# A change to a kernel

A Trainium2 kernel in raw Bass. Each change is traced through the code before it is run; then its result is given, and at the end why.

## The inputs

From the reference program:

~~~python
kernel_name = 'mk_prb_d1_jaxref_r8_197b30'
_drawn_inputs = setup_inputs
def setup_inputs(seed: int=0):
    np.random.seed(seed)
    _w = jnp.asarray
    def _L0_attn_setup():
        import jax, jax.numpy as jnp
        import numpy as np
        import math
        HIDDEN = 128
        HEADS = 16
        HEAD_DIM = HIDDEN // HEADS
        key = jax.random.key(seed)
        ks = jax.random.split(key, 7)
        B, S = (2, 256)
        scale = 1.0 / math.sqrt(HIDDEN)
        return {'x': jax.random.normal(ks[0], (B, S, HIDDEN), dtype=jnp.float32), 'Wq': jax.random.normal(ks[1], (HIDDEN, HIDDEN), dtype=jnp.float32) * scale, 'Wk': jax.random.normal(ks[2], (HIDDEN, HIDDEN), dtype=jnp.float32) * scale, 'Wv': jax.random.normal(ks[3], (HIDDEN, HIDDEN), dtype=jnp.float32) * scale, 'Wo': jax.random.normal(ks[4], (HIDDEN, HIDDEN), dtype=jnp.float32) * scale, 'quantum_phase': jax.random.normal(ks[5], (HEADS, HEAD_DIM), dtype=jnp.float32), 'quantum_amplitude': jnp.ones((HEADS, HEAD_DIM), dtype=jnp.float32)}
    _L0_attn_in = _L0_attn_setup()
    def _L0_ffn_setup():
        import jax, jax.numpy as jnp
        import numpy as np
        TOP_K = 2
        key = jax.random.key(seed)
        k1, k2, k3, k4 = jax.random.split(key, 4)
        B, S, H, F, E = (2, 256, 128, 352, 8)
        hidden_states = jax.random.normal(k1, (B, S, H), dtype=jnp.float32)
        wqkv = jax.random.normal(k2, (3 * E, H), dtype=jnp.float32) * 0.02
        w1 = jax.random.normal(k3, (E, 2 * F, H), dtype=jnp.float32) * 0.02
        w2 = jax.random.normal(k4, (E, H, F), dtype=jnp.float32) * 0.02
        return {'hidden_states': hidden_states, 'wqkv': wqkv, 'w1': w1, 'w2': w2}
    _L0_ffn_in = _L0_ffn_setup()
    _d = {'L0_attn_x': _L0_attn_in['x'], 'L0_attn_Wq': _L0_attn_in['Wq'], 'L0_attn_Wk': _L0_attn_in['Wk'], 'L0_attn_Wv': _L0_attn_in['Wv'], 'L0_attn_Wo': _L0_attn_in['Wo'], 'L0_attn_quantum_phase': _L0_attn_in['quantum_phase'], 'L0_attn_quantum_amplitude': _L0_attn_in['quantum_amplitude'], 'L0_ffn_wqkv': _L0_ffn_in['wqkv'], 'L0_ffn_w1': _L0_ffn_in['w1'], 'L0_ffn_w2': _L0_ffn_in['w2']}
    _x0 = _d['L0_attn_x']
    _d['L0_attn_x'] = jax.random.normal(jax.random.fold_in(jax.random.key(seed), 1), (1, 2048, 128), dtype=_x0.dtype)
    del _x0
    return _d
def setup_inputs(seed=0):
    import zlib
    import numpy as np
    out = dict(_drawn_inputs(seed))
    spreads = {'L0_attn_quantum_amplitude': (1.0, 0.6)}
    factors = {'L0_attn_Wq': 3.564,
     'L0_attn_Wk': 3.18,
     'L0_attn_quantum_phase': 3.175,
     'L0_ffn_wqkv': 8.0,
     'L0_ffn_w1': 8.0,
     'L0_ffn_w2': 8.0}
    for name, (base, spread) in spreads.items():
        noise = np.random.default_rng([zlib.crc32(name.encode()), seed]).standard_normal(out[name].shape)
        drawn = base * np.exp(spread * noise) if base else spread * noise
        out[name] = jnp.asarray(drawn.astype(out[name].dtype))
    for name, factor in factors.items():
        out[name] = (out[name] * factor).astype(out[name].dtype)
    return out
~~~

## The kernel

This version passes the check below. Parts that the changes do not touch are left out, as marked.

~~~python
from contextlib import ExitStack
import numpy as np
import concourse.bass as bass
from concourse import mybir
F32 = mybir.dt.float32
BF16 = mybir.dt.bfloat16
F16 = mybir.dt.float16
ALU = mybir.AluOpType
ACT = mybir.ActivationFunctionType
AX = mybir.AxisListType.X
P = 128
S = 2048
DM = 128
H = 16
D = 8
E = 8
F = 352
NT = S // P
CW = 512
NC = S // CW
# ... lines 21 to 26 left out
FP = NF * P
WITH_PLACE = DM + 4
ROWS = 2 * D
KQ = 1 + 3 * ROWS
HALF = S // 2
LARGE_GROUP, SMALL_GROUP = 3, 2
RING = LARGE_GROUP + SMALL_GROUP
PROBS = 3 * RING
PER_HEAD = NT * NC
SCORE_TILES = H * PER_HEAD
QUADS = PER_HEAD // NC
HALVES = 2
HW = CW // HALVES
SCORE_GROUPS = 2 * (SCORE_TILES // RING) + -(-(SCORE_TILES % RING) // LARGE_GROUP)
ROUNDS = -(-SCORE_TILES // RING)
SIDE_BANK = 5
FIRST_BANKS = (4, SIDE_BANK)
O_BANKS = (6, 7)
EXACT = 2
PLAIN = H - EXACT
JOBS = EXACT * NT * 2
FIRST_JOB_HEAD = 4
JOBS_A_HEAD = 8
JOB_QUAD = 4
PAIR_EXP_AT = 0
# ... lines 52 to 64 stand in the diff
ADD_AT = 12
ISQ8 = float(1.0 / np.sqrt(D))
TWO_PI = 2.0 * np.pi
PI_A = 6.28125
PI_B = float(np.float32(2.0 ** -20 * np.floor((TWO_PI - PI_A) * 2.0 ** 20)))
PI_C = float(TWO_PI - PI_A - PI_B)
ROUND = 12582912.0
# ... lines 72 to 78 stand in the diff
ROOT_STEPS = 2
LEAST = float(np.exp(-62.0))
MOST = 1e33
ONES = 3
STAGES = 4
OPERAND = 64.0
SHIFT_STEP = 2048.0
TO_SHIFT = OPERAND * OPERAND / SHIFT_STEP
ABOVE = 30.0 / ISQ8 * TO_SHIFT
def build(nc, x, Wq, Wk, Wv, Wo, phase, amp, wqkv, w1, w2, ident_in, desc_in, cs_in, sel_in, tri_in, below_in, count_in, heads_in, earlier_in, of_head_in, places_in, out):
    scratch = nc.dram_tensor("qk_parts", [2, H, 2, ROWS, S], F16, kind="Internal").ap()
    shift_rows = nc.dram_tensor("shift_rows", [H, S], F16, kind="Internal").ap()
    kept_x = nc.dram_tensor("kept_x", [P, S], F32, kind="Internal").ap()
    whole = nc.dram_tensor("whole_qk", [2, H, ROWS, S], F32, kind="Internal").ap()
    slots_x = nc.dram_tensor("slots_x", [GROUPS * GROUP * P, WITH_PLACE], F32, kind="Internal").ap()
    results = nc.dram_tensor("results", [2 * S + TILES * P, DM], F32, kind="Internal").ap()
    tiles_x = slots_x.rearrange("(n p) d -> p n d", p=P)
    results_v = results[0:2 * S, :].rearrange("(t p r) d -> p t r d", p=P, r=2)
    x_v = x.rearrange("a (t p) d -> p (a t) d", p=P)
    out_v = out.rearrange("a (t p) d -> p (a t) d", p=P)
    with ExitStack() as ctx:
        def sb(name, shape, dt):
            return ctx.enter_context(nc.sbuf_tensor(name, shape, dt))
        def sem(name):
            return ctx.enter_context(nc.semaphore(name))
        acc = sb("acc", [P, NT, DM], F32)
        xnT = sb("xnT", [P, S + 1], F32)
        big = sb("big", [P, 4, S], F32)
        whole_rotated = [big[:, i, :] for i in range(4)]
        probs = big[:].rearrange("p a n -> p (a n)").rearrange("p (a n) -> p a n", n=CW)
        store = sb("store", [P, 10 * S], F16)
        parts = store[:, 0:8 * S].rearrange("p (a b n) -> p a b n", a=4, b=2)
        attn = xnT[:, 0:S].rearrange("p (t d) -> p t d", d=DM)
# ... lines 112 to 114 left out
        staged = parts_f32[:, 0:STAGES * (2 * F + FP)].rearrange("p (a n) -> p a n", a=STAGES)
        w1_of = [staged[:, i, 0:2 * F] for i in range(STAGES)]
        w2_of = [staged[:, i, 2 * F:2 * F + FP].rearrange("p (f h) -> p f h", h=DM) for i in range(STAGES)]
        whole_x = parts_f32[:, 0:S]
        paired_x = parts_f32[:, 4 * S:5 * S]
        cs = sb("cs", [P, S], F32)
        hidT = cs[:, 0:2 * FP].rearrange("p (a f s) -> p a f s", a=2, f=NF)
        turned_gate = cs[:, 2 * FP:4 * FP].rearrange("p (a n) -> p a n", a=2)
        xg = cs[:, 4 * FP:4 * FP + 4 * DM].rearrange("p (a d) -> p a d", a=4)
# ... lines 124 to 148 left out
        wmat = sb("wmat", [P, 4, DM], F32)
# ... lines 150 to 158 left out
        mod_up = sb("mod_up", [P, 2], F32)
# ... lines 160 to 171 left out
        before = sb("before", [P, E, E], F32)
# ... lines 173 to 183 left out
        rotated = whole_rotated[0:2] + [second[:, i, :] for i in range(2)]
        squares = [big[:, 2 + i, 0:S // 2].bitcast(BF16) for i in range(2)]
        squares += [rotated[i][:, 0:S // 2].bitcast(BF16) for i in range(2, 4)]
# ... lines 187 to 196 left out
        osb = sb("osb", [P, CW], F32)
        osbT = sb("osbT", [P, CW], F32)
# ... lines 199 to 208 left out
        ps = ctx.enter_context(nc.psum_tensor("ps", [P, 8, CW], F32))
# ... lines 210 to 217 left out
        chosen_ready, rank_ps, slot_ready, owner_ready, zeros_ready, rows_ready, zeros_wr, scattered = (
            sem(n) for n in ("chosen_ready", "rank_ps", "slot_ready", "owner_ready", "zeros_ready", "rows_ready", "zeros_wr", "scattered"))
        norm_parts, kmean_ready = sem("norm_parts"), sem("kmean_ready")
        proj_ps, rot_ready, v_ps, v_ready, ones_ready = (sem(n) for n in ("proj_ps", "rot_ready", "v_ps", "v_ready", "ones_ready"))
# ... lines 222 to 236 left out
        staged_ld = [sem(f"staged_ld{i}") for i in range(STAGES)]
# ... lines 238 to 242 left out
        o_copied, o_turned, rden_ready, attn_ready = (sem(n) for n in ("o_copied", "o_turned", "rden_ready", "attn_ready"))
# ... lines 244 to 254 left out
        def first_of(g):
            return min(RING * (g // 2) + LARGE_GROUP * (g % 2), SCORE_TILES)
        def group_tiles(g):
            return range(first_of(g), first_of(g + 1))
        def bank_of(n):
            return n % RING
        def prob_of(n):
            return n % PROBS
        def tile_at(n):
            p, r = n // PER_HEAD, n % PER_HEAD
            s = r % 8
            return p, r // 8, s if s < NC else s - NC ^ 1, r % 2
        def tiles_of_quad(q):
            return range(NC * q, NC * q + NC)
        def groups_for(n):
            whole, rest = divmod(n, RING)
            return 2 * whole + -(-rest // LARGE_GROUP)
        def quads_for(n):
            return (n - 1) // NC + 1
        def job_in(half, k):
            r, i = k // NT, k % NT
            return r, i, half
        def near_keys(ap, i):
            first = (i - 2 + i % 2) // 2 % 4
            blocks = ap.rearrange("p (a n) -> p a n", n=2 * P)
            return blocks[:, 0::3, :] if first == 3 else blocks[:, first:first + 2, :]
        def jobs_before(p):
            return min(max(p - FIRST_JOB_HEAD, 0) * JOBS_A_HEAD, JOBS)
        def expert_step(r):
            m, step = divmod(r - EXPERTS_AT, ROUNDS_A_TILE)
            return (m, step) if 0 <= m <= TILES and step < 3 else (None, None)
        def result_round(m):
            return EXPERTS_AT + ROUNDS_A_TILE * (m + 1)
        def rounds():
            done, j, taken = 0, 0, [0, 0]
            for r in range(ROUNDS + 1):
                w = done // HALVES
                jobs, p = [], w // QUADS
                wanted = jobs_before(p + 1) - j if w % QUADS >= JOB_QUAD else 0
                half = (RING * r + 1) % 2
                for _ in range(min(wanted, 2 if wanted > (QUADS - w % QUADS) * NC // RING else 1)):
                    if taken[half] == JOBS // 2:
                        half = 1 - half
                    jobs.append((p, j, *job_in(half, taken[half])))
# ... lines 299 to 305 stand in the diff
        def quads_in(pieces):
            return [u // HALVES for u in pieces if u % HALVES == HALVES - 1]
        def groups_of_round(r):
            return range(2 * r, min(2 * r + 2, SCORE_GROUPS))
        def load_operands(eng, h, q, k, half, loaded):
            def one(ap):
                return ap.rearrange("o a r n -> (o a r) n")
            at = 64 * half
            cols = slice(HALF * half, HALF * half + HALF)
            eng.dma_start(q[at + 1:at + 1 + ROWS, :], one(scratch[0, bass.ds(h, 1), 0:1, :, :])).then_inc(loaded, 16)
            eng.dma_start(q[at + 1 + ROWS:at + KQ, :], one(scratch[0, bass.ds(h, 1), :, :, :])).then_inc(loaded, 16)
            eng.dma_start(k[at + 1:at + 1 + 2 * ROWS, :], one(scratch[1, bass.ds(h, 1), :, :, cols])).then_inc(loaded, 16)
            eng.dma_start(k[at + 1 + 2 * ROWS:at + KQ, :], one(scratch[1, bass.ds(h, 1), 0:1, :, cols])).then_inc(loaded, 16)
        def run_again(eng):
            eng.wait_ge(again_ready, 1)
            return eng.If(eng.value_load(again[0:1, 0:1], min_val=0, max_val=H * S) != 0)
        @block.sync
        def _(sp):
            for i in range(4):
                sp.dma_start(acc[:, 4 * i:4 * i + 4, :], x_v[:, 4 * i:4 * i + 4, :]).then_inc(x_in[i], 16)
            sp.dma_start(ident[:], ident_in).then_inc(ident_ld, 16)
            sp.dma_start(desc[:], desc_in).then_inc(const_ld, 16)
            sp.dma_start(sel[:], sel_in).then_inc(const_ld, 16)
            sp.dma_start(wqkv_sb[:], wqkv).then_inc(const_ld, 16)
            for i, w in enumerate((Wq, Wk, Wv, Wo)):
                sp.dma_start(wmat[:, i, :], w).then_inc(wmat_ld, 16)
            for dst, src in ((of_head, of_head_in), (heads, heads_in), (earlier, earlier_in)):
                sp.dma_start(dst[:], src).then_inc(head_ld, 16)
            sp.dma_start(cs[:], cs_in).then_inc(cs_ld, 16)
# ... lines 335 to 380 left out
            def stage_weights(m):
                if m == 0:
                    sp.wait_ge(owner_ready, 1)
                    sp.wait_ge(scratch_wr, 8 * 16)
                    sp.wait_ge(norm_parts, 4)
                    sp.wait_ge(v_ready, 4)
                after(sp, y_ready, m - STAGES + 1)
                e = sp.value_load(expert_of[0:1, m:m + 1], min_val=0, max_val=E - 1)
                k = m % STAGES
                sp.dma_start(w1_of[k], w1[bass.ds(e, 1), :, :].rearrange("o p f -> (o p) f")).then_inc(staged_ld[k], 16)
                sp.dma_start(w2_of[k], w2[bass.ds(e, 1), :, :, :].rearrange("o p f h -> (o p) f h")).then_inc(staged_ld[k], 16)
# ... lines 392 to 398 left out
            store_part(1, 1)
            store_shifts(0)
            sp.wait_ge(scratch_wr, 4 * 16)
            sp.wait_ge(rows_ready, 1)
            sp.wait_ge(order_ready, 1)
            h = sp.value_load(head_order[0:1, 0:1], min_val=0, max_val=H - 1)
            load_operands(sp, h, qa[0], ka[:, 0, :], 0, aug_ld[0])
            sp.wait_ge(shift_wr, 16)
            for half in range(2):
                load_shift(0, h, half)
            load_head(1)
            sp.wait_ge(wrap_ready, 1)
            sp.wait_ge(xt_ready, NC)
            sp.dma_start(kept_x, xnT[:, 0:S]).then_inc(x_kept, 16)
            for r, _, _ in rounds():
                m, step = expert_step(r)
                for p in range(2, PLAIN):
                    issued = groups_for(PER_HEAD * (p - 1))
                    if r == -(-issued // 2):
                        sp.wait_ge(score_ready, issued)
                        load_head(p)
                if r - 1 in PARTS_AT:
                    for part in range(2):
# ... lines 422 to 432 stand in the diff
                    sp.wait_ge(order_ready, 2)
                    for i in range(EXACT):
                        h = sp.value_load(head_order[0:1, PLAIN + i:PLAIN + i + 1], min_val=0, max_val=H - 1)
                        for half in range(2):
                            load_operands(sp, h, qe[:, i, :], ka[:, 2 + i, :], half, exact_ld)
                if step == 1 and m + STAGES - 1 < TILES:
                    stage_weights(m + STAGES - 1)
                if step == 1 and m % 2 == 1 and m // 2 + 2 < ROW_PAIRS:
                    load_rows(m // 2 + 2)
                if r == EXACT_AT:
                    load_exact_shifts()
            load_results()
            def attend_whole():
                sp.wait_ge(attn_ready, H)
                sp.dma_start(cs[:], cs_in).then_inc(whole_cs, 16)
                sp.wait_ge(fin_ready, 4)
                sp.dma_start(whole_x, kept_x).then_inc(whole_x_ld, 16)
                sp.wait_ge(w_rot, 16)
                for i in range(4):
                    g, which = i // 2, i % 2
                    for half in range(2):
                        sp.dma_start(whole[which, 8 * g:8 * g + 8, 8 * half:8 * half + 8, :].rearrange("h r n -> r h n"),
                                     whole_rotated[i][64 * half:64 * half + 64, :]).then_inc(whole_wr, 16)
# ... lines 456 to 470 left out
        def _(pool):
# ... lines 472 to 477 left out
            nc.gpsimd.tensor_tensor(squared_w[:], wmat[:, 0:2, :], wmat[:, 0:2, :], ALU.mult).then_inc(squared_ready, 1)
            for c in range(NC):
                if c < NC - 1:
# ... lines 481 to 483 left out
                nc.gpsimd.tensor_tensor(paired_x[:, CW * c:CW * c + CW], xnT[:, CW * c:CW * c + CW], xnT[:, CW * c + 1:CW * c + CW + 1],
# ... lines 485 to 503 left out
            pool.wait_ge(slot_ready, 1)
# ... lines 505 to 509 left out
            result_at = {RING * result_round(m) // NC + 1: m for m in range(TILES)}
            for w in range(SCATTER_AT, H * QUADS):
                i = w - SCATTER_AT
                if i < 2 * NT:
                    pool.wait_ge(pv_done, w * HALVES)
# ... lines 515 to 518 left out
                if w % QUADS == 0 and w // QUADS + 1 < H:
                    pool.wait_ge(pv_done, w * HALVES)
                    head_values(w // QUADS + 1)
# ... lines 522 to 524 left out
        def _(act):
# ... lines 526 to 533 left out
            for c in range(NC):
                act.wait_ge(xt_ps, c + 1)
                nc.scalar.copy(xnT[:, CW * c:CW * c + CW], ps[:, c % 2, :]).then_inc(xt_ready, 1)
            act.wait_ge(xt_ready, 1)
            nc.scalar.copy(xnT[:, S:S + 1], xnT[:, 0:1]).then_inc(wrap_ready, 1)
# ... lines 539 to 544 left out
            def high_part(i):
                act.wait_ge(rot_ready, 4 * (i + 1))
                nc.scalar.copy(parts[:, i, 0, :], rotated[i]).then_inc(hi_ready, 1)
# ... lines 548 to 571 left out
            def gate_of(m):
                act.wait_ge(a_ready, m + 1)
                after(act, hidT_ready, m - 1)
                nc.scalar.activation(turned_gate[:, m % 2, :], ps[:, SIDE_BANK, 0:FP], ACT.Tanh, scale=0.5).then_inc(gate_ready, 1)
            def weights(g):
                tiles = group_tiles(g)
                act.wait_ge(score_ready, g + 1)
                if tiles[-1] >= PROBS:
                    act.wait_ge(pv_done, quads_for(tiles[-1] - PROBS + 1) * HALVES)
# ... lines 581 to 583 left out
            def project(r):
                for q in range(4):
                    act.wait_ge(at_ps, 4 * r + q + 1)
                    nc.scalar.copy(attnT[:, 0:S].rearrange("p (c b j) -> p b c j", c=NC, j=32)[:, 4 * q:4 * q + 4, :, :],
                                   ps[:, q, :].rearrange("p (b c j) -> p b c j", b=4, c=NC)).then_inc(at_ready, 1)
# ... lines 589 to 601 left out
            with run_again(act):
                with act.Fori(0, H) as h:
                    for t in range(NT):
                        act.wait_ge(w_score, h * NT + (t + 1))
                        nc.scalar.activation(probs[:, 0:NC, :], ps[:, 0:NC, :], ACT.Exp, scale=ISQ8).then_inc(w_exp, 1)
                project(1)
        @block.vector
        def _(dve):
            chain = [0]
            def then(ins):
                chain[0] += 1
                ins.then_inc(dve_step, 1)
                dve.wait_ge(dve_step, chain[0])
            for t in range(NT):
                if t % 4 == 0:
                    dve.wait_ge(x_in[t // 4], 16)
                ins = nc.vector.bn_stats(stats[:, t, :], acc[:, t, :])
            then(ins)
            for t in range(NT):
                ins = nc.vector.bn_aggr(mv[:, t, :], stats[:, t, :])
            then(ins)
# ... lines 623 to 631 left out
            then(nc.vector.reciprocal(rstd[:], ve[:, 1, :]))
            then(nc.vector.tensor_tensor(ve[:, 2, :], rstd[:], rstd[:], ALU.mult))
            then(nc.vector.tensor_tensor(ve[:, 3, :], ve[:, 2, :], ve[:, 0, :], ALU.mult))
            then(nc.vector.tensor_scalar(ve[:, 2, :], ve[:, 3, :], -0.5, 1.5, ALU.mult, ALU.add))
            then(nc.vector.tensor_tensor(rstd[:], rstd[:], ve[:, 2, :], ALU.mult))
            for t in range(NT):
                nc.vector.tensor_scalar(xn[:, t, :], acc[:, t, :], mv[:, t, 0:1], rstd[:, t:t + 1],
                                        ALU.subtract, ALU.mult).then_inc(xn_ready, 1)
            dve.wait_ge(sin_ready, 1)
            then(nc.vector.tensor_tensor(ang[:, 6, :], ang[:, 5, :], ang[:, 5, :], ALU.mult))
            then(nc.vector.tensor_scalar(ang[:, 7, :], ang[:, 6, :], -2.0, 1.0, ALU.mult, ALU.add))
            then(nc.vector.tensor_tensor(mod[:], ang[:, 7, :], ang[:, 1, :], ALU.mult))
            then(nc.vector.tensor_scalar(mod_up[:], mod[:, 0:2], OPERAND, None, ALU.mult))
            dve.wait_ge(wmat_ld, 4 * 16)
            nc.vector.tensor_scalar(wo_mod[:], wmat[:, 3, :], mod[:, 2:3], float(1.0 / np.sqrt(2.0)), ALU.mult, ALU.mult).then_inc(wo_ready, 1)
            dve.wait_ge(cs_ld, 16)
            def rest(i):
                if i >= 2:
                    nc.vector.tensor_copy(parts[:, i, 0, :], rotated[i]).then_inc(hi_ready, 1)
                dve.wait_ge(hi_ready, i + 1)
                nc.vector.tensor_tensor(parts[:, i, 1, :], rotated[i], parts[:, i, 0, :], ALU.subtract).then_inc(parts_ready, 1)
            def rotate(n):
                i, c = n // NC, n % NC
# ... lines 655 to 660 stand in the diff
                                                    accum_out=square_sum[:, i:i + 1]))
                nc.vector.tensor_copy(square_kept[:, i - 2:i - 1], square_sum[:, i:i + 1]).then_inc(norm_parts, 1)
            def other_of_second():
                of_square = mean_square[:, :, HALF_HEADS:H]
                x, root, step, twice = (roots[:, i, :, :] for i in range(4))
                then(nc.vector.tensor_scalar(x, of_square, SPREAD * SPREAD, None, ALU.mult))
                then(nc.vector.tensor_scalar(root_bits, x_bits, 1, None, ALU.logical_shift_right))
                then(nc.vector.tensor_scalar(root_bits, root_bits, -1.0, ROOT_GUESS, ALU.mult, ALU.add))
                for _ in range(ROOT_STEPS):
                    then(nc.vector.tensor_tensor(step, root, root, ALU.mult))
                    then(nc.vector.tensor_tensor(twice, step, x, ALU.mult))
                    then(nc.vector.tensor_scalar(step, twice, -0.5, 1.5, ALU.mult, ALU.add))
                    then(nc.vector.tensor_tensor(root, root, step, ALU.mult))
                nc.vector.tensor_tensor(other[:, HALF_HEADS:H, :].rearrange("p h t -> p t h"), x, root, ALU.mult).then_inc(other_ready, 1)
            def key_weights(g):
                dve.wait_ge(const_ld, 3 * 16)
                dve.wait_ge(norm_parts, 2 * g + 2)
                nc.vector.tensor_scalar(sel16[:, g, :], sel[:], (square_sum[:, 1:2], square_kept[:, 1:2])[g], 1.0 / S,
                                        ALU.mult, ALU.mult).then_inc(kmean_ready, 1)
            def mean_squares(g):
                heads_of = slice(HALF_HEADS * g, HALF_HEADS * g + HALF_HEADS)
                dve.wait_ge(square_ps, g + 1)
                nc.vector.tensor_copy(mean_square[:, :, heads_of],
                                      ps[:, FIRST_BANKS[g], 0:NT * HALF_HEADS].rearrange("p (t h) -> p t h", t=NT)).then_inc(square_ready, 1)
            def shifts(g):
                dve.wait_ge(other_ps, g + 1)
                nc.vector.tensor_scalar(shift[:, g, :], ps[:, SIDE_BANK, P:2 * P], -TO_SHIFT, None, ALU.mult).then_inc(shift_ready, 1)
            def reach_of_heads():
# ... lines 689 to 693 left out
                then(nc.vector.tensor_scalar(reach[:, 0:1], ps[:, SIDE_BANK, 0:1], reach[:, 1:2], None, ALU.mult))
                nc.vector.tensor_tensor(reach[:, 2:3], reach[:, 0:1], ps[:, SIDE_BANK, 1:2], ALU.mult).then_inc(reach_ready, 1)
            def take_reach():
                dve.wait_ge(reach_ps, 1)
                then(nc.vector.tensor_copy(rank[:, 0, :], ps[0:1, SIDE_BANK, 2:2 + H]))
# ... lines 699 to 707 left out
            def order_heads(first, last, n):
                count = last - first
                by_place = rank[:, 1, 0:n].unsqueeze(1).to_broadcast([1, count, n])
                pairs = [rank_pairs[:, i, 0:count, 0:n] for i in range(3)]
                then(nc.vector.tensor_tensor(pairs[0], by_place, heads[:, first:last].unsqueeze(2).to_broadcast([1, count, n]), ALU.is_equal))
                then(nc.vector.tensor_tensor(pairs[2], pairs[0], heads[:, 0:n].unsqueeze(1).to_broadcast([1, count, n]), ALU.mult))
                then(nc.vector.tensor_reduce(rank[:, 2, first:last], pairs[2], AX, ALU.add))
                nc.vector.tensor_scalar(head_order[:, first:last], rank[:, 2, first:last], float(H - 1), None, ALU.min).then_inc(order_ready, 1)
# ... lines 716 to 725 left out
            for n in range(8):
                rotate(n)
# ... lines 728 to 739 left out
            for n in range(8, 12):
                rotate(n)
# ... lines 742 to 776 left out
            def assign_slots():
# ... lines 778 to 788 left out
                nc.vector.tensor_copy(slot[:], slot_f[:]).then_inc(slot_ready, 1)
# ... lines 790 to 799 left out
            def take_a(m):
# ... lines 801 to 803 left out
                nc.vector.scalar_tensor_tensor(turned_gate[:, k, :], turned_gate[:, k, :], 1.0, ps[:, SIDE_BANK, 0:FP],
                                               ALU.add, ALU.mult).then_inc(a_taken, 1)
            def take_g(m):
# ... lines 807 to 810 left out
                nc.vector.scalar_tensor_tensor(hidT[:, k, :, :].rearrange("p f s -> p (f s)"), turned_gate[:, k, :], 0.5,
                                               ps[:, SIDE_BANK, 0:FP], ALU.mult, ALU.mult).then_inc(hidT_ready, 1)
            def result_out(m):
                dve.wait_ge(y_ready, m + 1)
                after(dve, y_wr[m % 4], m // 4 * 16)
                nc.vector.tensor_scalar(y[:, m % 4, :], ps[:, SIDE_BANK, FP:FP + DM], weight_of[:, m:m + 1], None,
# ... lines 817 to 848 left out
            def copy_out(p):
                dve.wait_ge(pv_done, QUADS * (p + 1) * HALVES)
# ... lines 851 to 865 left out
                dve.wait_ge(m_ready, j + 1)
                nc.vector.tensor_reduce(m4[:, NT * r + i, c:c + 1], ps[:, O_BANKS[(p - 1) % 2], :], AX, ALU.max).then_inc(m_reduced, 1)
            def make_exact_shift(p):
                dve.wait_ge(m_reduced, JOBS)
                nc.vector.tensor_reduce(mx[:], m4[:], AX, ALU.max).then_inc(mx_ready, 1)
                dve.wait_ge(mxT_ready, 1)
                nc.vector.tensor_scalar(exact_shift[:], ps[0:EXACT * NT, O_BANKS[(p - 1) % 2], 0:P], -1.0 / SHIFT_STEP, -ABOVE,
                                        ALU.mult, ALU.add).then_inc(exact_shift_ready, 1)
            for r, jobs, pieces in rounds():
                m, step = expert_step(r)
                for job in jobs:
                    take_max(*job)
                if r in SQUARES_AT:
                    square_late(2 + SQUARES_AT.index(r))
                if r == SECOND_AT:
                    key_weights(1)
                    mean_squares(1)
                    dve.wait_ge(square_ready, 2)
                    other_of_second()
                if r == SECOND_AT + 2:
                    shifts(1)
                if r == SECOND_AT + 3:
                    order_rest()
                for w in quads_in(pieces):
# ... lines 890 to 898 stand in the diff
                    if p == H - 1 and k == ADD_AT:
                        add_results()
                if step == 0:
                    if m < TILES:
                        rows_out(m)
                    if m > 0:
                        result_out(m - 1)
                if step == 1 and m < TILES:
                    take_a(m)
                if step == 2 and m < TILES:
# ... lines 909 to 919 stand in the diff
                if r == EXPERTS_AT + 3:
                    rows_of_results()
            copy_out(H - 1)
            normalise(H - 1)
            dve.wait_ge(sums_kept, H)
            all_sums = weight_sums[:].rearrange("p h t -> p (h t)")
            then(nc.vector.tensor_scalar(in_range[:, 0, :], all_sums, LEAST, None, ALU.is_ge))
            then(nc.vector.scalar_tensor_tensor(in_range[:, 1, :], all_sums, MOST, in_range[:, 0, :], ALU.is_le, ALU.mult))
            nc.vector.tensor_reduce(fine[:], in_range[:, 1, :], AX, ALU.add).then_inc(fine_ready, 1)
            def add_attention(r, q):
                dve.wait_ge(fin_ps, 4 * r + q + 1)
                nc.vector.tensor_tensor(total[:, 4 * q:4 * q + 4, :], acc[:, 4 * q:4 * q + 4, :],
                                        ps[:, SUM_BANKS[q], :].rearrange("p (t d) -> p t d", t=4), ALU.add).then_inc(fin_ready, 1)
            dve.wait_ge(y_added, 8)
            dve.wait_ge(fine_ps, 1)
            then(nc.vector.tensor_scalar(missing[:], ps[0:1, 7, 0:1], -1.0, float(H * S), ALU.mult, ALU.add))
            nc.vector.tensor_copy(again[:], missing[:]).then_inc(again_ready, 1)
            for q in range(4):
                add_attention(0, q)
            def attend_whole():
                dve.wait_ge(whole_cs, 16)
                for n in range(16):
                    i, c = n // NC, n % NC
                    dve.wait_ge(w_proj, n + 1)
                    nc.vector.scalar_tensor_tensor(whole_rotated[i][:, CW * c:CW * c + CW], ps[:, n % 2, :], mod[:, i // 2:i // 2 + 1],
                                                   cs[:, CW * c:CW * c + CW], ALU.mult, ALU.mult).then_inc(w_rot, 1)
# ... lines 946 to 948 left out
                with dve.Fori(0, H) as h:
# ... lines 950 to 952 left out
                    for i in range(NT):
                        dve.wait_ge(w_max, h * NT + (i + 1))
                        nc.vector.tensor_reduce(whole_mx[:, i:i + 1], ps[:, 0:NC, :].rearrange("p c n -> p (c n)"), AX, ALU.max).then_inc(w_taken, 1)
# ... lines 956 to 960 left out
                    nc.vector.transpose(osbT[:], osb[:]).then_inc(w_turned, 1)
                    dve.wait_ge(w_turned, h + 1)
                    nc.vector.reciprocal(rden[:], turned[:, :, D:D + 1]).then_inc(w_rden, 1)
                    dve.wait_ge(w_rden, h + 1)
                    nc.vector.tensor_tensor(attn[:, :, bass.ds(h * D, D)], turned[:, :, 0:D], rden[:].to_broadcast([P, NT, D]), ALU.mult).then_inc(w_head, 1)
            with run_again(dve):
                attend_whole()
                for q in range(4):
                    add_attention(1, q)
        @block.tensor
        def _(pe):
            pe.wait_ge(ident_ld, 16)
            pe.wait_ge(const_ld, 3 * 16)
            nc.tensor.transpose(ps[:, 2, 0:3 * E], wqkv_sb[:], ident[0:3 * E, 0:3 * E]).then_inc(wqkv_ps, 1)
            def turn_x(c):
                if c >= 2:
                    pe.wait_ge(xt_ready, c - 1)
                for k in range(4):
                    pe.wait_ge(xn_ready, 4 * c + k + 1)
                    ins = nc.tensor.transpose(ps[:, c % 2, P * k:P * k + P], xn[:, 4 * c + k, :], ident[:])
                ins.then_inc(xt_ps, 1)
            def rotate(n):
                i, c = n // NC, n % NC
# ... lines 984 to 997 stand in the diff
                    pe.wait_ge(paired_ready, t // 4 + 1)
                if t % 4 == 0 and t >= 8:
                    pe.wait_ge(v_ready, t // 4 - 1)
                ins = nc.tensor.matmul(ps[:, 6 + t // 4 % 2, DM * (t % 4):DM * (t % 4) + DM],
                                       paired_x[:, P * t:P * t + P], wmat[:, 2, :], start=True, stop=True)
                if t % 4 == 3:
                    ins.then_inc(v_ps, 1)
            def square_sums(g):
                pe.wait_ge(norm_parts, 2 * g + 2)
                pe.wait_ge(kmean_ready, g + 1)
                for t in range(NT):
                    at = t * HALF_HEADS
                    ins = nc.tensor.matmul(ps[:, FIRST_BANKS[g], at:at + HALF_HEADS], squares[2 * g][:, P * t:P * t + P], sel16[:, g, :],
                                           start=True, stop=True)
                ins.then_inc(square_ps, 1)
            def turn_other(g):
                pe.wait_ge(other_ready, g + 1)
                nc.tensor.transpose(ps[:, SIDE_BANK, P:2 * P],
                                    other[:, HALF_HEADS * g:HALF_HEADS * g + HALF_HEADS, :].rearrange("p h t -> p (h t)"),
                                    ident[:]).then_inc(other_ps, 1)
            def column_norms():
                pe.wait_ge(squared_ready, 1)
                pe.wait_ge(ones_ready, ONES)
                for which in range(2):
                    ins = nc.tensor.matmul(ps[:, SIDE_BANK, which:which + 1], squared_w[:, which, :], ones[:, 0:1], start=True, stop=True)
                ins.then_inc(norms_ps, 1)
            def sum_by_head():
                pe.wait_ge(reach_ready, 1)
                pe.wait_ge(head_ld, 3 * 16)
                nc.tensor.matmul(ps[0:1, SIDE_BANK, 2:2 + H], reach[:, 2:3], of_head[:], start=True, stop=True).then_inc(reach_ps, 1)
            def mix_tokens(t):
                ins = nc.tensor.matmul(ps[:, 5, 3 * E * t:3 * E * t + 3 * E], xnT[:, P * t:P * t + P], wqkvT[:], start=True, stop=True)
                if t == NT - 1:
                    ins.then_inc(mix_ps, 1)
# ... lines 1032 to 1041 left out
            rotate(0)
            turn_x(2)
            rotate(1)
            column_norms()
            turn_x(3)
            rotate(2)
            rotate(3)
            sum_by_head()
            for n in range(4, 8):
                rotate(n)
            for t in range(8):
                values(t)
            rotate(8)
            rotate(9)
            rotate(10)
# ... lines 1057 to 1060 left out
            rotate(11)
# ... lines 1062 to 1066 left out
            def widen(m, b, ready):
                if m == 0:
                    pe.wait_ge(order_ready, 2)
                    pe.wait_ge(slot_ready, 1)
                pe.wait_ge(staged_ld[m % STAGES], (m // STAGES + 1) * 32)
# ... lines 1072 to 1076 left out
                for f, (f0, n) in enumerate(FCH):
                    for c in range(0, n, 32):
                        ins = nc.tensor.matmul(ps[c:c + 32, SIDE_BANK, P * f:P * f + P],
                                               w1_of[m % STAGES][:, F * b + f0 + c:F * b + f0 + c + 32],
                                               xgT[:, m % 2, :], start=True, stop=True, tile_position=(0, c))
                ins.then_inc(ready, 1)
            def result(m):
                pe.wait_ge(hidT_ready, m + 1)
                after(pe, y_copied, m)
                for f, (f0, n) in enumerate(FCH):
                    for c in range(0, P, 32):
                        ins = nc.tensor.matmul(ps[c:c + 32, SIDE_BANK, FP:FP + DM], hidT[0:n, m % 2, f, c:c + 32],
                                               w2_of[m % STAGES][0:n, f, :], start=f == 0, stop=f == NF - 1, tile_position=(0, c))
                ins.then_inc(y_ready, 1)
            def expert_work(r):
# ... lines 1092 to 1095 left out
                elif step == 1 and m < TILES:
                    widen(m, 0, a_ready)
                elif step == 2 and m < TILES:
                    widen(m, 1, g_ready)
            def project(r, q):
# ... lines 1101 to 1104 left out
                for k in range(4):
                    ins = nc.tensor.transpose(ps[:, q, P * k:P * k + P], attn[:, 4 * q + k, :], ident[:])
                ins.then_inc(at_ps, 1)
            def project_out(r, q):
                for k in range(4):
                    t = 4 * q + k
                    ins = nc.tensor.matmul(ps[:, SUM_BANKS[q], DM * k:DM * k + DM], attnT[:, P * t:P * t + P], wo_mod[:], start=True, stop=True)
                ins.then_inc(fin_ps, 1)
# ... lines 1113 to 1118 left out
                pe.wait_ge(at_ready, 4 * r + 4)
                for q in range(4):
                    project_out(r, q)
            def operands(p):
                if p < PLAIN:
                    return qa[p % 2][:], ka[:, p % 2, :]
                return qe[:, p - PLAIN, :], ka[:, 2 + p - PLAIN, :]
            def scores(g):
                after(pe, exp_done, g - 1)
                for n in group_tiles(g):
                    p, o, c, b = tile_at(n)
                    if n % PER_HEAD == 0 and p < PLAIN:
                        pe.wait_ge(aug_ld[p % 2], (p // 2 + 1) * 10 * 16)
                    elif n % PER_HEAD == 0:
                        pe.wait_ge(exact_shift_ld, EXACT * 2 * 16)
                    q, k = operands(p)
                    at = 64 * b
                    ins = nc.tensor.matmul(ps[:, bank_of(n), :], k[at:at + KQ, P * o:P * o + P], q[at:at + KQ, CW * c:CW * c + CW],
                                           start=True, stop=True, tile_position=(at, 0))
                ins.then_inc(score_ready, 1)
            def weighted_values(u):
                w, half = u // HALVES, u % HALVES
                p, k = w // QUADS, w % QUADS
                tiles = tiles_of_quad(w)
# ... lines 1143 to 1150 stand in the diff
                    after(pe, m_reduced, jobs_before(p))
                    if jobs_before(p) == JOBS:
                        pe.wait_ge(exact_shift_ready, 1)
                if k == 0 and half == 0:
                    return
                if k == 0:
                    cols = slice(0, CW)
                for n in tiles:
                    _, o, c, b = tile_at(n)
                    ins = nc.tensor.matmul(ps[32 * c:32 * c + 32, O_BANKS[p % 2], cols], vh[:, p % 2, o + 8 * b, :],
                                           probs[:, prob_of(n), cols], start=k == 0, stop=u == QUADS * HALVES * (p + 1) - 1, tile_position=(0, 32 * c))
                ins.then_inc(pv_done, HALVES if k == 0 else 1)
            def max_job(p, j, r, i, c):
                if j == 0:
                    pe.wait_ge(exact_ld, EXACT * 8 * 16)
                pe.wait_ge(o_copied, p)
                after(pe, m_reduced, j)
                at = 64 * c
                nc.tensor.matmul(ps[:, O_BANKS[(p - 1) % 2], :], qe[at:at + KQ, r, P * i:P * i + P],
                                 near_keys(ka[at:at + KQ, 2 + r, :], i), start=True, stop=True,
                                 tile_position=(at, 0)).then_inc(m_ready, 1)
            def turn_maxima(p):
                pe.wait_ge(mx_ready, 1)
                nc.tensor.transpose(ps[0:EXACT * NT, O_BANKS[(p - 1) % 2], 0:P], mx[:], ident[:]).then_inc(mxT_ready, 1)
            def between(w):
                p, k = w // QUADS, w % QUADS
                if jobs_before(p) < JOBS and jobs_before(p + 1) == JOBS and k == QUADS - 2:
                    turn_maxima(p)
            pe.wait_ge(wo_ready, 1)
            pe.wait_ge(rot_ready, 12)
            pe.wait_ge(v_ready, 4)
            for r, jobs, pieces in rounds():
                for job in jobs[:-1]:
                    max_job(*job)
                for g in groups_of_round(r):
                    scores(g)
                    if g == 2 * r:
                        for job in jobs[-1:]:
# ... lines 1189 to 1196 stand in the diff
                if r == SECOND_AT + 2:
                    turn_other(1)
                for u in pieces:
                    weighted_values(u)
                    if u % HALVES == HALVES - 1:
                        between(u // HALVES)
                expert_work(r)
            project_all(0)
            def attend_whole():
                pe.wait_ge(whole_x_ld, 16)
                for n in range(16):
                    i, c = n // NC, n % NC
                    g, which = i // 2, i % 2
                    after(pe, w_rot, n - 1)
                    for half in range(2):
                        ins = nc.tensor.matmul(ps[64 * half:64 * half + 64, n % 2, :], wmat[:, which, 64 * g:64 * g + 64],
                                               whole_x[:, CW * c:CW * c + CW], start=True, stop=True, tile_position=(0, 64 * half))
                    ins.then_inc(w_proj, 1)
                with pe.Fori(0, H) as h:
                    pe.wait_ge(whole_ld, h * 32 + 32)
                    pe.wait_ge(w_rows, h * 2 + 3)
                    for i in range(NT):
                        if i > 0:
                            pe.wait_ge(w_taken, h * NT + i)
                        for c in range(NC):
                            ins = nc.tensor.matmul(ps[:, c, :], whole_q[:, P * i:P * i + P], whole_k[:, CW * c:CW * c + CW], start=True, stop=True)
                        ins.then_inc(w_max, 1)
# ... lines 1224 to 1226 left out
                    for t in range(NT):
                        for c in range(NC):
                            ins = nc.tensor.matmul(ps[:, c, :], whole_k[:, P * t:P * t + P], whole_q[:, CW * c:CW * c + CW], start=True, stop=True)
                        ins.then_inc(w_score, 1)
                        pe.wait_ge(w_exp, h * NT + (t + 1))
                        for c in range(NC):
                            ins = nc.tensor.matmul(ps[32 * c:32 * c + 32, 4, :], vh[:, 0, t, :], probs[:, c, :],
                                                   start=t == 0, stop=t == NT - 1, tile_position=(0, 32 * c))
                        ins.then_inc(w_pv, 1)
# ... lines 1236 to 1281 left out
~~~

## The check

Each version is built for the chip and then run in the instruction-level simulator with its race detector on. The run must end, and the outputs must be finite and agree with the reference within bounds. A version can fail by a data race, a semaphore race, a deadlock, NaN or inf, wrong values, a read of memory that it has not written, or a refusal by the build. The simulator fills memory that was never written with NaN and refuses most reads of bytes that still belong to an earlier tile.

## Change 1, to the kernel above

~~~diff
--- before.py
+++ after.py
@@ -52,13 +52,17 @@
 TOP_EXP_AT = 7
 RANK_AT = 7
 GATES_AT = 8
-SECOND_AT = 22
+SECOND_AT = 23
 EXPERTS_AT = 37
 SCATTER_AT = 11
 ROUNDS_A_TILE = 4
 LATE_AT = 10
-PARTS_AT = (15, 17)
-SQUARES_AT = (19, 20)
+LATE = 2 * (16 - 12)
+ROTATIONS = 12 + LATE
+PARTS_AT = (15, 18)
+SQUARES_AT = (20, 21)
+STAGE_AT = 28
+FIRST_NORMALISED = 7
 HALF_HEADS = H // 2
 EARLY = HALF_HEADS - EXACT
 EXACT_AT = 156
@@ -72,7 +76,7 @@
 PI_DOWN = 3.1415925
 LOWEST = -3.0e38
 EPS = 1e-5
-PROJ_BANKS = (2, 3, 0, 1, 2, 3, 0, 1, 2, 3, 0, 1, 7, 5, 7, 5)
+PROJ_BANKS = (2, 3, 0, 1, 2, 3, 0, 1, 2, 3, 0, 1)
 SUM_BANKS = (4, 6, 5, 0)
 SPREAD = 4.3
 ROOT_GUESS = float(0x5F3759DF)
@@ -299,7 +303,7 @@
                     taken[half] += 1
                     j += 1
                 ready = min(RING * r, SCORE_TILES) // NC * HALVES
-                even = (RING * HALVES * r - NC) // NC
+                even = (RING * HALVES * r - NC) // NC - (2, 1, 1)[r - 2] if 2 <= r < 5 else (RING * HALVES * r - NC) // NC
                 pieces = range(done, max(ready if r == ROUNDS else min(ready, even), done))
                 done = pieces.stop
                 yield r, jobs, pieces
@@ -422,11 +426,12 @@
                         store_part(2 + PARTS_AT.index(r - 1), part)
                 if r == SECOND_AT + 3:
                     store_shifts(1)
+                if r == STAGE_AT:
+                    for first in range(STAGES - 1):
+                        stage_weights(first)
                 if r == EXPERTS_AT - 2:
                     load_rows(0)
                     load_rows(1)
-                    for first in range(STAGES - 1):
-                        stage_weights(first)
                     sp.dma_start(carried[:], slots_x[0:TILES * P, DM:WITH_PLACE].rearrange("(n p) k -> p n k", p=P)).then_inc(carried_ld, 16)
                 if r == EXPERTS_AT:
                     sp.wait_ge(rows_ready, 2)
@@ -655,6 +660,12 @@
                 dve.wait_ge(proj_ps, n + 1)
                 nc.vector.scalar_tensor_tensor(rotated[i][:, CW * c:CW * c + CW], ps[:, PROJ_BANKS[n], :], mod_up[:, i // 2:i // 2 + 1],
                                                cs[:, CW * c:CW * c + CW], ALU.mult, ALU.mult).then_inc(rot_ready, 1)
+            def rotate_late(j):
+                n, side = 12 + j // 2, j % 2
+                i, first = n // NC, CW * (n % NC) + HW * side
+                dve.wait_ge(proj_ps, 12 + j + 1)
+                nc.vector.scalar_tensor_tensor(rotated[i][:, first:first + HW], ps[:, SIDE_BANK, HW * side:HW * side + HW], mod_up[:, i // 2:i // 2 + 1],
+                                               cs[:, first:first + HW], ALU.mult, ALU.mult).then_inc(rot_ready, 1)
             def square_late(i):
                 dve.wait_ge(parts_ready, i + 1)
                 then(nc.vector.scalar_tensor_tensor(squares[i], parts[:, i, 0, :], 1.0 / (OPERAND * OPERAND), parts[:, i, 0, :], ALU.mult, ALU.mult,
@@ -890,9 +901,9 @@
                     p, k = w // QUADS, w % QUADS
                     if p >= 1 and k == 0:
                         copy_out(p - 1)
-                    if p == 1 and k == 2:
+                    if p == 1 and k == FIRST_NORMALISED:
                         dve.wait_ge(x_kept, 16)
-                    if p >= 1 and k == 2:
+                    if p >= 1 and k == (FIRST_NORMALISED if p == 1 else 2):
                         normalise(p - 1)
                     if jobs_before(p) < JOBS and jobs_before(p + 1) == JOBS and k == QUADS - 2:
                         make_exact_shift(p)
@@ -909,11 +920,11 @@
                     take_g(m)
                 if r == RANK_AT:
                     assign_slots()
-                if LATE_AT <= r < LATE_AT + 4:
+                if LATE_AT <= r < LATE_AT + LATE:
                     dve.wait_ge(rot_ready, 12 + r - LATE_AT)
-                    rotate(12 + r - LATE_AT)
+                    rotate_late(r - LATE_AT)
                 if r in PARTS_AT:
-                    dve.wait_ge(rot_ready, 16)
+                    dve.wait_ge(rot_ready, (12, ROTATIONS)[PARTS_AT.index(r)])
                     rest(2 + PARTS_AT.index(r))
                 if r == GATES_AT:
                     place_tokens()
@@ -984,14 +995,21 @@
                 g, which = i // 2, i % 2
                 if n < 4:
                     pe.wait_ge(xt_ready, max(c + 1, n + 1))
-                elif n < 12:
+                else:
                     pe.wait_ge(rot_ready, n - 3)
-                else:
-                    pe.wait_ge(rot_ready, max(n - 1, 12))
-                    pe.wait_ge(slot_ready, 1)
                 for half in range(2):
                     ins = nc.tensor.matmul(ps[64 * half:64 * half + 64, PROJ_BANKS[n], :], wmat[:, which, 64 * g:64 * g + 64],
                                            xnT[:, CW * c:CW * c + CW], start=True, stop=True, tile_position=(0, 64 * half))
+                ins.then_inc(proj_ps, 1)
+            def rotate_late(j):
+                n, side = 12 + j // 2, j % 2
+                i, first = n // NC, CW * (n % NC) + HW * side
+                pe.wait_ge(rot_ready, 12 + j)
+                pe.wait_ge(slot_ready, 1)
+                for half in range(2):
+                    ins = nc.tensor.matmul(ps[64 * half:64 * half + 64, SIDE_BANK, HW * side:HW * side + HW],
+                                           wmat[:, i % 2, 64 * (i // 2):64 * (i // 2) + 64], xnT[:, first:first + HW],
+                                           start=True, stop=True, tile_position=(0, 64 * half))
                 ins.then_inc(proj_ps, 1)
             def values(t):
                 if t % 4 == 0:
@@ -1143,8 +1161,6 @@
                 cols = slice(HW * half, HW * half + HW)
                 if half == 0:
                     pe.wait_ge(exp_done, groups_for(tiles[-1] + 1))
-                if u == QUADS * HALVES:
-                    pe.wait_ge(rot_ready, 16)
                 if k == 0 and half == 0:
                     pe.wait_ge(vh_ready, p + 1)
                     after(pe, o_copied, p - 1)
@@ -1189,8 +1205,8 @@
                             max_job(*job)
                 if r == RANK_AT:
                     rank_tokens()
-                if LATE_AT <= r < LATE_AT + 4:
-                    rotate(12 + r - LATE_AT)
+                if LATE_AT <= r < LATE_AT + LATE:
+                    rotate_late(r - LATE_AT)
                 if r == SECOND_AT:
                     pe.wait_ge(slot_ready, 1)
                     square_sums(1)
~~~

### Trace

1. The hunks in order.
 - Constants: `SECOND_AT` 22→23; new `LATE = 8`, `ROTATIONS = 20`, `STAGE_AT = 28`, `FIRST_NORMALISED = 7`; `PARTS_AT` (15, 18); `SQUARES_AT` (20, 21).
 - `PROJ_BANKS` loses its last four entries (7, 5, 7, 5).
 - `rounds()`: `even` is reduced by 2, 1, 1 for r = 2, 3, 4.
 - SP: the first three `stage_weights` move from round 35 to round 28.
 - DVE: new `rotate_late(j)` on half of bank 5; `normalise(0)` and its `x_kept` wait move from k = 2 to k = 7; eight late rounds; `rest(2)` waits for `rot_ready` 12, `rest(3)` for 20.
 - PE: `rotate` loses its n >= 12 arm; new `rotate_late`; the `rot_ready` 16 wait at u = 32 goes; eight late rounds.

2. Indices of the late projections. n = 12 + j//2 and side = j%2 with j = 0..7 give n = 12, 12, 13, 13, ..., 15, 15, so i = 3 always. `first` runs 0, 256, 512, ..., 1792, covering all 2048 columns of `rotated[3]` once. The weights `wmat[:, i % 2, 64 * (i // 2):...]` give which = 1, g = 1, as `rotate` gave for n = 12..15. `mod_up[:, i // 2]` is column 1. Shapes: the matmul output is 64 partitions × 256 fp32 and the moving operand 256 columns; the DVE reads [128, 256] from PSUM plus one SBUF tensor. That is one tensor input from PSUM, which the Trainium skill's PSUM page allows. `PROJ_BANKS[n]` is now indexed only by n = 0..11, as both engines call `rotate` up to 11.

3. Semaphores of the late chain. Twelve early `rotate` calls leave `proj_ps` = 12 and `rot_ready` = 12. PE j = 0 waits for `rot_ready` 12, writes, and sets `proj_ps` to 13; the DVE waits for 13 and sets `rot_ready` to 13. Middle, j = 4 (round 14): PE waits for 16, DVE for `proj_ps` 17. Last, j = 7 (round 17): PE waits for 19, DVE for 20, ending at `rot_ready` = 20 = `ROTATIONS`. Every PE write into bank 5 follows the DVE's read of the previous half, so no PE write meets a DVE read there. The bank-wide clearing of written bits by start=True harms nothing: each half is one matmul per partition half, already evacuated. The two `half` matmuls use column tiles 0 and 64 of one row tile, on different partitions.

4. Does another user of bank 5 overlap rounds 10 to 17? Scores use `n % RING`, banks 0..4; outputs use 6 and 7. `rank_tokens` at round 7 is covered by `slot_ready`. `square_sums(1)` comes at round 23 on PE behind `norm_parts` 4, later than all late reads on the DVE. Expert work starts at 37. The old n = 13 wrote bank 5 under `max(12, 12)` = 12 plus `slot_ready`, exactly what j = 0 has, so an earlier reader is ordered no more weakly than before; `place_tokens` is left out.

5. What did the removed wait at u = 32 protect? Head 1 writes `O_BANKS[1]` = 7, which n = 12 and 14 formerly used. Nothing late uses bank 7 now. Its earlier users, `values` (6 + t//4 % 2), are covered by `pe.wait_ge(v_ready, 4)` before the rounds. Closed for bank 7.

6. Is `xnT` still read when `attn` (the same bytes) is first written? `rotate_late` reads `xnT` up to round 17. Running `rounds()`: stops are r=1: 1; r=2: min(4, 4-2) = 2; r=3: min(6, 6-1) = 5; r=4: 9-1 = 8; r=5: 11; r=13: 31; r=14: 34; r=16: 39; r=17: 41; r=18: 44; r=19: 46; r=20: 49. `normalise(0)` belongs to w = 23, complete at u = 47, so round 20. By then the DVE has waited for `proj_ps` 20 in round 17, and matmuls complete in program order, so every PE read of `xnT` is over. At the old k = 2 (u = 37, round 16) it would have met the reads; the move is what keeps this right. The `x_kept` wait moved with it, directly before the write, so the DMA read into `kept_x` is covered.

7. Does `osb` survive the longer gap? `copy_out(0)` runs at w = 16, round 14; `copy_out(1)` at w = 32, u = 65, and stop 66 comes at round 27. `normalise(0)` at 20 lies between them. The bodies are partly left out, but DVE order is kept.

8. Can the shorter early pieces deadlock? PE `scores(2r+1)` wants `exp_done` 2r, so tiles up to 5r-1 exponentiated, so `pv_done` of `quads_for(5r-15)*2`. r = 4: quads_for(5) = 2, needs 4; issued after round 3: 5. r = 5: quads_for(10) = 3, needs 6; issued 8. r = 6: needs 8; issued 11. At r = 3 the last tile is 14 < 15, no wait. From r = 5 `done` equals the old value, so jobs (from head 4) are unchanged. The index `(2, 1, 1)[r - 2]` stays in 0..2. `pv_done` counts both halves with k = 0 once, whatever the round split.

9. Can PE and DVE lock in the late rounds? PE round 14 does `rotate_late(4)` before pieces 31..33 and needs only `rot_ready` 16 from DVE round 13. DVE `copy_out(0)` in round 14 wants `pv_done` 32, supplied by u = 31 in that PE round. PE round 15 then needs 17, from the DVE's round 14 after `copy_out(0)`. Each wait points backwards; no cycle.

10. Parts and squares. `rotated[2]` is n = 8..11, complete at `rot_ready` 12, so `rest(2)` at 15 reads finished bytes. In that round the DVE has already waited for 17 in the late branch, so the lowered 12 weakens nothing. `rest(3)` at 18 waits for 20, the last late write. SP stores at rounds 16 and 19. `square_late` at 20 and 21 waits for `parts_ready` 3 and 4 before overwriting `rotated[2]` and `rotated[3]`. `square_sums(1)` and `key_weights(1)` at 23 wait for `norm_parts` 4. The later steps, at 25 and 26, move together on all engines through `SECOND_AT`.

11. Early staging. Slots are 704 + 384 = 1088 fp32 (F = 352, FP = 384, given NF = 3, defined in a left-out line); slots 0..2 cover f16 0..6528, inside `parts[0]` and `parts[1]`. Their DMA readers are covered by `scratch_wr` 8*16, square readers by `norm_parts` 4, both waited for in `stage_weights(0)` itself. `paired_x` starts at fp32 4S = 8192, clear. Does a dependence on `load_rows` running first remain? The waits named are the function's own. Other views of `store` may stand in left-out lines 112 and 113; no printed one conflicts.

12. Could SP block too early at 28? It waits for DVE round 21 and `owner_ready`. SP's rounds 28 to 35 hold no other action: `load_head(3)` is at ceil(51/2) = 26 and `load_head(4)` at ceil(77/2) = 39. So nothing is withheld that the old order supplied. `load_rows` now follows the `norm_parts` wait, which lies behind all late reads of `cs`, where `xg` lives.

13. Weighing. No printed line gives a fault. The riskiest access is the write of `attn` over `xnT` with projections running to round 17; `k == (FIRST_NORMALISED if p == 1 else 2)` puts it in round 20, behind the DVE's `proj_ps` 20 wait. The remaining risk is in left-out readers of `rot_ready` and left-out aliases of `second` and `store`. The forecast is a pass.

Verdict before the run: it passes the check (chance of passing: 87 in 100).

### Result

The version passed the check. It also gave the right result on a Trainium2 chip.

## Why change 1 passed

A near version failed with a data race:

~~~text
RaceCondition: Single-core race (core 0)
WRITE(xnT) without proper synchronization with prior op READ(xnT) which is PE instruction #330, but this WRITE is only synchronized with PE instructions through #315.
Prior Instruction I-5831 :  PE Matmult out=[dt.float32@ps_set+264704:[[4096, 64], [1, 256]]] in=[dt.float32@xnT_set+1536:[[2049, 128], [1, 256]], dt.float32@wmat_set+192:[[512, 128], [1, 64]]] start_tensor_calc=True stop_tensor_calc=True tile_size=(128, 64) tile_position=(0, 64)  update:S[proj_ps]++1
[cut]
~~~

From that version to this one:

~~~diff
--- before.py
+++ after.py
@@ -63,4 +63,5 @@
 SQUARES_AT = (20, 21)
 STAGE_AT = 28
+FIRST_NORMALISED = 7
 HALF_HEADS = H // 2
 EARLY = HALF_HEADS - EXACT
@@ -901,7 +902,7 @@
                     if p >= 1 and k == 0:
                         copy_out(p - 1)
-                    if p == 1 and k == 2:
+                    if p == 1 and k == FIRST_NORMALISED:
                         dve.wait_ge(x_kept, 16)
-                    if p >= 1 and k == 2:
+                    if p >= 1 and k == (FIRST_NORMALISED if p == 1 else 2):
                         normalise(p - 1)
                     if jobs_before(p) < JOBS and jobs_before(p + 1) == JOBS and k == QUADS - 2:
~~~

The easiest place to break was `normalise(0)`, whose write into `attn` reuses the bytes of `xnT[:, 0:S]`. `rotate_late` keeps reading `xnT` in rounds 10 to 17.

The near version, with `normalise(0)` still at `k == 2`, failed there. Its message names a write to `xnT` against PE instruction #330. That matmul reads from element 1536 with width 256, has `tile_position=(0, 64)`, and updates `proj_ps`, which fits only j = 6 (n = 15, side 0), issued in round 16.

w = 18 completes at u = 37, also in round 16. The DVE loops over `quads_in(pieces)` before its own `rotate_late` in that round. So it had only waited for `proj_ps` 18, that is j = 5; #315 is likely that matmul. The read of j = 7 was still to come, in round 17.

Here `FIRST_NORMALISED = 7` places the write at w = 23, u = 47, round 20. By then `dve.wait_ge(proj_ps, 12 + j + 1)` with j = 7 has waited for 20 in round 17. Matmuls complete in program order (Trainium skill, TensorE page), so all `xnT` reads of the late projections are finished. The `x_kept` wait moved too and still precedes the write.

The rule, from the message: a write needs a wait that covers another engine's earlier read of the same bytes.

The trace in hindsight. The forecast was right. Step 6 decided it: it put the old write at u = 37 in round 16 and the new one at u = 47 in round 20, which the near version's message bears out.

Step 12 is false in "SP's rounds 28 to 35 hold no other action": round 35 is `EXPERTS_AT - 2` and holds `load_rows(0)`, `load_rows(1)` and the `carried` DMA; the empty rounds are 29 to 34. The conclusion stands: no printed producer of the waits in `stage_weights(0)` lies later than DVE round 21, though the setter of `owner_ready` is left out.

Steps 4, 7, 11 and 13 rested partly on left-out lines: `place_tokens`, the bodies around `osb`, other views of `store`, and aliases of `second`. The pass shows no failure there in the simulator; the chip run gave right values separately.

To carry over. When a change spreads reads of a buffer over more rounds, find the first later write through any alias of it, and check that the writer has by then waited for the last read, counting the order of blocks inside the round.
